# A change to a kernel

A Trainium2 kernel in raw Bass. Each change is traced through the code before it is run; then its result is given, and at the end why.

## The inputs

From the reference program:

~~~python
kernel_name = 'mk_prb_d1_jaxref_r8_5b882e'
~~~

The reference program's inputs, by name, type and shape:

~~~text
L0_attn_x: float32 [16, 256, 128]
L0_attn_Wq: float32 [128, 128]
L0_attn_bq: float32 [128]
L0_attn_Wk: float32 [128, 128]
L0_attn_bk: float32 [128]
L0_attn_Wv: float32 [128, 128]
L0_attn_bv: float32 [128]
L0_attn_Wo: float32 [128, 128]
L0_attn_bo: float32 [128]
L0_attn_phase_modulators: float32 [16, 16]
L0_attn_interference_weights: float32 [16]
L0_ffn_gate_w: float32 [8, 128]
L0_ffn_w1: float32 [8, 128, 512]
L0_ffn_b1: float32 [8, 512]
L0_ffn_w2: float32 [8, 512, 128]
L0_ffn_b2: float32 [8, 128]
~~~

## The kernel

This version passes the check below. Parts that the changes do not touch are left out, as marked.

~~~python
import numpy as np
import concourse.bass as bass
from concourse import mybir
from contextlib import ExitStack
def attention_and_experts(nc, x, Wq, bq, Wk, bk, Wv, bv, Wo, bo, phase, weights, gate_w, w1, b1, w2, b2, out):
    f32, bf16, i32 = mybir.dt.float32, mybir.dt.bfloat16, mybir.dt.int32
    ALU, ACT, AX = mybir.AluOpType, mybir.ActivationFunctionType, mybir.AxisListType
    ds = bass.ds
    BATCH, SEQ, D = x.shape
    W, H = phase.shape
    HD = D // H
    E, _, DFF = w1.shape
    P = 128
    TOK = BATCH * SEQ
    TILES = TOK // P
    QT = SEQ // P
    SIDES = 2
    SIDE_B = BATCH // SIDES
    SIDE_TILES = TILES // SIDES
    SIDE_TOK = TOK // SIDES
    UNITS = SIDES * H
    BLK = QT * SEQ
    COLS = SIDE_B * BLK
    BANK = 512
# ... lines 25 to 27 left out
    FCH = DFF // P
    SCALE = 1.0 / np.sqrt(HD)
# ... lines 30 to 38 left out
    OTW = (BANK // P) * GR
# ... lines 40 to 45 left out
    parts_dram = nc.dram_tensor("qk_parts", (2, SIDES, D, PARTS, SIDE_TOK), bf16, kind="Internal").ap()
    slots_dram = nc.dram_tensor("dispatched", (E * CAP + TOK, D), f32, kind="Internal").ap()
    expert_dram = nc.dram_tensor("expert_out", (E * CAP, D), f32, kind="Internal").ap()
    TB = BANK // P
    NQ = TOK // BANK
    NQ_SIDE = NQ // SIDES
    CHUNKS = 4
    CH = TILES // CHUNKS
    WH = W // 2
# ... lines 55 to 57 left out
    with ctx:
        def sb(name, shape, dt=f32):
            return ctx.enter_context(nc.sbuf_tensor(name, shape, dt))
        def sem(name):
            return ctx.enter_context(nc.semaphore(name))
        ident = sb("ident", [P, P])
# ... lines 64 to 69 left out
        wq_s, wk_s, wv_s, wo_s = (sb(n, [P, D]) for n in ("wq_s", "wk_s", "wv_s", "wo_s"))
        bq_s, bk_s = sb("bq_s", [P, 1]), sb("bk_s", [P, 1])
        bv_s, bo_s = sb("bv_s", [P, D]), sb("bo_s", [P, D])
        gw_s = sb("gw_s", [P, E])
        b1_s = sb("b1_s", [P, E, FCH])
        iw_s = sb("iw_s", [P, W])
        cw = sb("cw", [P, UNITS * W])
        base = sb("base", [P, TILES, D])
        xnT = sb("xnT", [P, TOK])
        heads = xnT
# ... lines 80 to 82 left out
        T = [sb(f"T{i}", [P, COLS]) for i in range(2)]
        Pr = [sb(f"Pr{i}", [P, COLS]) for i in range(RING)]
        work = sb("work", [P, 2 * CAP + 4 * DFF])
        PARTW = PARTS * BANK // 2
        part = [work[:, i * PARTW:(i + 1) * PARTW].bitcast(bf16).rearrange("p (i c) -> p i c", i=PARTS) for i in range(2)]
        part0 = [Pr[m // NQ_SIDE][:, (m % NQ_SIDE) * PARTW:(m % NQ_SIDE + 1) * PARTW].bitcast(bf16).rearrange("p (i c) -> p i c", i=PARTS)
                 for m in range(2 * NQ_SIDE)]
        rest = [work[:, 2 * PARTW + i * BANK:2 * PARTW + (i + 1) * BANK] for i in range(2)]
        e_x = [region[:, i * CAP:(i + 1) * CAP].rearrange("p (t d) -> p t d", d=D) for i in range(2)]
        e_h = region[:, 2 * CAP:2 * CAP + FCH * CAP].rearrange("p (f c) -> p f c", f=FCH)
# ... lines 93 to 104 left out
        pv_s = [sb(f"pv_s{i}", [P, BANK]) for i in range(2)]
# ... lines 106 to 117 left out
        banks = [ctx.enter_context(nc.psum_tensor(f"bank{i}", [P, BANK], f32)) for i in range(7)]
        bank_b = ctx.enter_context(nc.psum_tensor("bank_b", [P, 2 * BANK], bf16))
        pv_bank, tr_bank, sc_bank, x_bank = banks[0:2], banks[2], banks[3:5], banks[5:7]
# ... lines 121 to 127 left out
        def load_stack(sp, u, par, c0=0, n=SIDE_TOK, done=None):
# ... lines 129 to 131 left out
            to = slice(0, n) if done else slice(c0, c0 + n)
# ... lines 133 to 138 left out
        def store_parts(sp, m):
            n, kind = m // 2, m % 2
            col = (n % NQ_SIDE) * BANK
            src = part0[m] if n < NQ_SIDE else part[m % 2]
            sp.dma_start(parts_dram[kind, n // NQ_SIDE, :, :, col:col + BANK], src).then_inc(parts_out[m // 4 if n < NQ_SIDE else m % 2], 16)
        def v_to_tiles(n, bank):
            side, ts = n // NQ_SIDE, (n % NQ_SIDE) * TB
            size = H * SIDE_TILES * HD
            dst = Vall[:, side * size:(side + 1) * size].rearrange("p (h t d) -> p t h d", h=H, d=HD)
            return nc.vector.tensor_tensor(dst[:, ts:ts + TB, :, :], bank[:, :].rearrange("p (t h d) -> p t h d", h=H, d=HD),
                                           bv_s[:, :].rearrange("p (h d) -> p h d", d=HD).unsqueeze(1).to_broadcast([P, TB, H, HD]), ALU.add)
        setup = ExitStack()
        with setup:
            def ssem(name):
                return setup.enter_context(nc.semaphore(name))
            zeros = T[1][:, COLS - ZCOLS:COLS]
            phase_s = T[0][:, 0:W * H]
            ph = T[0][:, W * H:5 * W * H].rearrange("p (a b) -> p a b", a=4)
            stats = T[0][:, 1280:1280 + 6 * TILES].rearrange("p (t s) -> p t s", s=6)
            wsq = T[0][:, 2048:2048 + 2 * D]
            brow = T[0][0:1, 2560:2560 + 2 * D]
            bound = T[0][0:1, 3072:3072 + 4 * D]
            one = T[0][0:1, 3584:3588]
            gb_rows = T[1][0:E * FCH, 0:2 * P].rearrange("p (a b) -> p a b", a=2)
            one_root = T[1][:, 2 * P:2 * P + 1]
            x_in = [ssem(f"x_in{c}") for c in range(CHUNKS)]
            bias_in, root_table = ssem("bias_in"), ssem("root_table")
            wqk_in, w_in, zeroed, pool_const = ssem("wqk_in"), ssem("w_in"), ssem("zeroed"), ssem("pool_const")
            chain, pool_chain, var_ready, root_ready, rstd_ready, xn_ready = (ssem(n) for n in (
# ... lines 168 to 176 stand in the diff
                def _(sp):
                    xv = x.rearrange("b (t p) d -> p (b t) d", p=P)
                    for c in range(CHUNKS):
                        sp.dma_start(base[:, c * CH:(c + 1) * CH, :], xv[:, c * CH:(c + 1) * CH, :]).then_inc(x_in[c], 16)
                        if c == 0:
                            for dst, src in ((wq_s, Wq), (wk_s, Wk)):
                                sp.dma_start(dst[:, :], src).then_inc(wqk_in, 16)
                    sp.dma_start(phase_s, phase.rearrange("w h -> (w h)").partition_broadcast(P)).then_inc(small_in, 16)
                    sp.dma_start(brow[:, 0:D], bq.rearrange("(a d) -> a d", a=1)).then_inc(small_in, 16)
                    sp.dma_start(brow[:, D:2 * D], bk.rearrange("(a d) -> a d", a=1)).then_inc(small_in, 16)
                    sp.dma_start(iw_s[:, :], weights.partition_broadcast(P)).then_inc(small_in, 16)
                    sp.dma_start(bv_s[:, :], bv.partition_broadcast(P)).then_inc(small_in, 16)
                    sp.dma_start(bo_s[:, :], bo.partition_broadcast(P)).then_inc(small_in, 16)
                    sp.dma_start(gb_rows[0:E * FCH, 0, :], b1.rearrange("e (f p) -> (e f) p", p=P)).then_inc(small_in, 16)
                    sp.dma_start(gb_rows[0:E, 1, :], gate_w).then_inc(small_in, 16)
                    for dst, src in ((wv_s, Wv), (wo_s, Wo)):
# ... lines 193 to 197 left out
                    for m in range(2 * NQ_SIDE):
                        sp.wait_ge(part3, m + 1)
                        store_parts(sp, m)
                        if m == 5:
                            sp.wait_ge(pool_const, 13)
                            sp.wait_ge(parts_out[0], 16 * NQ_SIDE)
                            load_stack(sp, 0, 0, 0, SIDE_TOK // 2)
                    sp.wait_ge(parts_out[1], 16 * NQ_SIDE)
# ... lines 206 to 209 left out
                def _(pool):
                    pool.memset(one_col[:, :], 1.0).then_inc(root_table, 1)
                    pool.memset(zeros, 0.0).then_inc(const_ready, 1)
                    pool.memset(ident[:, :], 0.0).then_inc(pool_const, 1)
# ... lines 214 to 216 left out
                    for m in (ident, identb):
# ... lines 218 to 238 left out
                    def link(ins):
                        pool_steps[0] += 1
                        ins.then_inc(pool_chain, 1)
                        pool.wait_ge(pool_chain, pool_steps[0])
                    pool.wait_ge(wqk_in, 32)
                    nc.gpsimd.tensor_tensor(wsq[:, 0:D], wq_s[:, :], wq_s[:, :], ALU.mult).then_inc(w_squared, 1)
                    nc.gpsimd.tensor_tensor(wsq[:, D:2 * D], wk_s[:, :], wk_s[:, :], ALU.mult).then_inc(w_squared, 1)
                    pool.wait_ge(small_in, SMALL)
                    link(nc.gpsimd.tensor_scalar(ph[:, 0, :], phase_s, 1.0 / TWO_PI, 0.25, ALU.mult, ALU.add))
                    link(nc.gpsimd.tensor_scalar(ph[:, 1, :], ph[:, 0, :], ROUND, None, ALU.add))
                    link(nc.gpsimd.tensor_scalar(ph[:, 0, :], ph[:, 1, :], -ROUND, None, ALU.add))
                    for i, c in enumerate((C1, C2, C3)):
                        source, product, rest_ = ((phase_s, 1, 2), (ph[:, 2, :], 1, 3), (ph[:, 3, :], 1, 2))[i]
                        link(nc.gpsimd.tensor_scalar(ph[:, product, :], ph[:, 0, :], -c, None, ALU.mult))
# ... lines 253 to 265 stand in the diff
                    root(0)
                    root(1)
                    def copy_xT(n):
                        act.wait_ge(xT_made, n + 1)
                        nc.scalar.activation(xnT[:, n * BANK:(n + 1) * BANK], banks[n % 2][:, :], ACT.Copy).then_inc(xT_copied, 1)
                    def first_part(m):
                        act.wait_ge(proj, m + 1)
                        nc.scalar.activation(part0[m][:, 0, :], banks[2 + m % 4][:, :], ACT.Identity,
                                             bias=(bq_s, bk_s)[m % 2][:, :]).then_inc(part1, 1)
                    def second_part(m):
                        act.wait_ge(rest1, m + 1)
                        nc.scalar.activation(part0[m][:, 1, :], rest[m % 2], ACT.Copy).then_inc(part2, 1)
                    copy_xT(0)
                    act.wait_ge(bias_in, 32)
                    for m in range(2 * NQ_SIDE):
                        first_part(m)
                        if m % 2 == 0 and m // 2 + 1 < NQ_SIDE:
                            copy_xT(m // 2 + 1)
# ... lines 284 to 291 stand in the diff
                    nc.scalar.activation(ph[:, 2, :], ph[:, 1, :], ACT.Sin).then_inc(sine, 1)
                @block.vector
                def _(dve):
                    count = [0]
                    def link(ins):
                        count[0] += 1
                        ins.then_inc(chain, 1)
                        dve.wait_ge(chain, count[0])
                    def moments(c):
                        dve.wait_ge(x_in[c], 16)
                        for t in range(c * CH, (c + 1) * CH):
                            ins = nc.vector.bn_stats(stats[:, t, :], base[:, t, :])
                        link(ins)
                        for t in range(c * CH, (c + 1) * CH):
                            ins = nc.vector.bn_aggr(mv[:, t, :], stats[:, t, :])
# ... lines 307 to 314 stand in the diff
                        link(nc.vector.scalar_tensor_tensor(ln[:, 4, s], ln[:, 3, s], -0.5, ln[:, 0, s], ALU.mult, ALU.mult))
                        nc.vector.scalar_tensor_tensor(ln[:, 5, s], ln[:, 4, s], 1.5, ln[:, 2, s], ALU.add, ALU.mult).then_inc(rstd_ready, 1)
                    def normalise(c):
                        inverse_root(c)
                        dve.wait_ge(rstd_ready, c + 1)
                        for t in range(c * CH, (c + 1) * CH):
                            nc.vector.tensor_scalar(xn[:, t, :], base[:, t, :], mv[:, t, 0:1], ln[:, 5, t:t + 1],
                                                    ALU.subtract, ALU.mult).then_inc(xn_ready, 1)
                    for c in range(2):
                        moments(c)
                    for c in range(2):
                        normalise(c)
                    def rest_of(m):
                        dve.wait_ge(part1, m + 1)
                        if m >= 2:
                            dve.wait_ge(part3, m - 1)
                        nc.vector.scalar_tensor_tensor(rest[m % 2], banks[2 + m % 4][:, :], (bq_s, bk_s)[m % 2][:, :],
                                                       part0[m][:, 0, :], ALU.add, ALU.subtract).then_inc(rest1, 1)
# ... lines 333 to 341 stand in the diff
                            third_part(m - 1)
# ... lines 343 to 352 stand in the diff
                    link(nc.vector.tensor_tensor(brow, bound[:, 0:2 * D], bound[:, 2 * D:4 * D], ALU.add))
                    link(nc.vector.reduce_max(one[:, 0:2], brow.rearrange("a (k p) -> a k p", p=D), AX.X))
# ... lines 355 to 371 stand in the diff
                        pe.wait_ge(xn_ready, (n + 1) * TB)
                        if n >= 2:
                            pe.wait_ge(xT_copied, n - 1)
                        for i in range(TB):
                            ins = nc.tensor.transpose(banks[n % 2][:, i * P:(i + 1) * P], xn[:, n * TB + i, :], ident[:, :])
                        ins.then_inc(xT_made, 1)
                    pe.wait_ge(const_ready, 3)
                    turn_x(0)
                    pe.wait_ge(wqk_in, 32)
                    for n in range(NQ_SIDE):
                        pe.wait_ge(xT_copied, n + 1)
                        for kind, w in enumerate((wq_s, wk_s)):
                            m = 2 * n + kind
                            if m >= 4:
                                pe.wait_ge(rest1, m - 3)
                            nc.tensor.matmul(banks[2 + m % 4][:, :], w[:, :], xnT[:, n * BANK:(n + 1) * BANK],
                                             start=True, stop=True).then_inc(proj, 1)
                            if kind == 0 and n + 1 < NQ_SIDE:
                                turn_x(n + 1)
# ... lines 391 to 409 stand in the diff
                return att.enter_context(nc.semaphore(name))
            rows_in = [asem(f"rows_in{i}") for i in range(2)]
            ROWS = PARTS * 16
            sc_made, sc_read = asem("sc_made"), asem("sc_read")
            split, nm_turned, nm_copied = asem("split"), asem("nm_turned"), asem("nm_copied")
# ... lines 415 to 421 stand in the diff
                "route", "gate_in", "gate_exp", "mask_ready", "index_ready"))
            scattered, gathered, pool_comb, base_ready = asem("scattered"), [asem(f"gathered{c}") for c in range(CHUNKS)], asem("pool_comb"), asem("base_ready")
            fc_in = [asem(f"fc_in{i}") for i in range(2)]
            fc_out, h_ready, stored0 = asem("fc_out"), asem("h_ready"), asem("stored0")
            QK1 = 3 * NQ_SIDE
            C0 = QK1 + 1
            V0 = C0 + 2
            V1 = NQ_SIDE
            EI = 2 + 2 * FCH + CT
            X0 = V0 + V1
            XO = X0 + E * EI
            def pool_side1(pool):
                for t in range(SIDE_TILES, TILES):
                    nc.gpsimd.tensor_scalar(xn[:, t, :], base[:, t, :], mv[:, t, 0:1], ln[:, 5, t:t + 1],
                                            ALU.subtract, ALU.mult).then_inc(xn1_ready, 1)
            def pe_side1(pe, w):
                if w < QK1:
                    c, what = w // 3, w % 3
                    n = NQ_SIDE + c
                    if w >= 2:
                        pe.wait_ge(x_read, w - 1)
                    if what == 0:
                        pe.wait_ge(xn1_ready, (c + 1) * TB)
                        for q in range(TB):
                            ins = nc.tensor.transpose(x_bank[w % 2][:, q * P:(q + 1) * P], xn[:, n * TB + q, :], ident[:, :])
                    else:
                        pe.wait_ge(x_read, 3 * c + 1)
                        ins = nc.tensor.matmul(x_bank[w % 2][:, :], (wq_s, wk_s)[what - 1][:, :], xnT[:, n * BANK:(n + 1) * BANK],
                                               start=True, stop=True)
                    ins.then_inc(x_made, 1)
                else:
                    if w == QK1:
                        pe.wait_ge(x_read, QK1 - 1)
                    share = TILES // (W - QK1)
                    for t in range((w - QK1) * share, (w - QK1 + 1) * share):
                        ins = nc.tensor.matmul(x_bank[QK1 % 2][:, t * E:(t + 1) * E], xnT[:, t * P:(t + 1) * P], gw_s[:, :], start=True, stop=True)
                    if w == W - 1:
                        ins.then_inc(x_made, 1)
            def dve_side1(dve, w):
# ... lines 461 to 468 left out
                n = NQ_SIDE + c
# ... lines 470 to 475 left out
                if what == 0:
                    nc.vector.tensor_copy(xnT[:, n * BANK:(n + 1) * BANK], x_bank[w % 2][:, :]).then_inc(x_read, 1)
# ... lines 478 to 480 left out
                dve.wait_ge(parts_out[j % 2], 16 * (NQ_SIDE + j // 2))
# ... lines 482 to 485 left out
            PARTS1 = 2 * NQ_SIDE
            SIDE1_EARLY = 6
            def sp_side1(sp, i0, i1):
                for i in range(i0, i1):
                    sp.wait_ge(side_parts, i + 1)
                    store_parts(sp, 2 * NQ_SIDE + i)
# ... lines 492 to 500 left out
            def pe_v1(pe, w):
                if w >= W - 2 * V1:
                    k, part_ = (w - (W - 2 * V1)) // 2, w % 2
                    i = V0 + k
                    pe.wait_ge(x_read, i - 1)
                    for q in range(part_ * TB // 2, (part_ + 1) * TB // 2):
                        t = (NQ_SIDE + k) * TB + q
                        ins = nc.tensor.matmul(x_bank[i % 2][:, q * D:(q + 1) * D], xnT[:, t * P:(t + 1) * P], wv_s[:, :], start=True, stop=True)
                    if part_:
                        ins.then_inc(x_made, 1)
            def dve_v1(dve, w):
                if w >= W - 2 * V1 and w % 2:
                    k = (w - (W - 2 * V1)) // 2
                    dve.wait_ge(x_made, V0 + k + 1)
                    v_to_tiles(NQ_SIDE + k, x_bank[(V0 + k) % 2]).then_inc(x_read, 1)
            def dve_routing(dve, w):
# ... lines 517 to 519 left out
                def link(ins):
                    n[0] += 1
                    ins.then_inc(route, 1)
                    dve.wait_ge(route, n[0])
# ... lines 524 to 526 left out
                if w == 4:
# ... lines 528 to 531 left out
                    link(nc.vector.scalar_tensor_tensor(g[2], g[0], 0.0, order8[:, :].unsqueeze(1).to_broadcast(te), ALU.is_ge, ALU.mult))
# ... lines 533 to 548 left out
                if w == 12:
                    link(nc.vector.tensor_tensor(g[5], g[2], g[4], ALU.add))
                    link(nc.vector.tensor_tensor(g[2], g[5], g[3], ALU.mult))
                    link(nc.vector.reduce_sum(r[:, 4, :], g[2], AX.X))
                if w == 13:
                    link(nc.vector.tensor_tensor(g[5], g[3], ebase[:, :].unsqueeze(1).to_broadcast(te), ALU.mult))
# ... lines 555 to 557 left out
                if w == 14:
# ... lines 559 to 561 left out
                    link(nc.vector.tensor_tensor(r[:, 9, :], r[:, 8, :], r[:, 6, :], ALU.mult))
                    link(nc.vector.tensor_tensor(r[:, 8, :], r[:, 9, :], token_row[:, :], ALU.add))
                if w == 15:
                    nc.vector.tensor_copy(idx_scatter[:, :], r[:, 8, :]).then_inc(index_ready, 1)
                    link(nc.vector.tensor_tensor(r[:, 9, :], r[:, 7, :], r[:, 6, :], ALU.mult))
                    nc.vector.tensor_copy(idx_gather[:, :], r[:, 9, :]).then_inc(index_ready, 1)
                    nc.vector.tensor_tensor(r[:, 0, :], r[:, 3, :], r[:, 6, :], ALU.mult).then_inc(index_ready, 1)
            links = {4: 2, 5: 2, 6: 2, 7: 2, 8: 2, 9: 2, 10: 2, 11: 2, 12: 3, 13: 4, 14: 5, 15: 1}
            ROUTED = [sum(links.get(v, 0) for v in range(w)) for w in range(W)]
# ... lines 571 to 573 left out
            def pool_scatter(pool, c):
                if c == 0:
                    pool.wait_ge(index_ready, 3)
                for t in range(c * CH, (c + 1) * CH):
# ... lines 578 to 589 left out
            def pe_expert(pe, e, pair_e, par, w):
# ... lines 591 to 596 left out
                if w < 2:
                    for t in range(w * TB, min(CT, (w + 1) * TB)):
                        ins = nc.tensor.transpose(bank[:, (t % TB) * P:(t % TB + 1) * P], e_x[par][:, t, :], ident[:, :])
                elif w < 2 + 2 * FCH:
# ... lines 601 to 605 left out
                else:
                    t = w - 2 - 2 * FCH
                    if t == 0:
                        pe.wait_ge(x_read, e * EI + (X0 + 2 + 2 * FCH))
                    for f in range(FCH):
                        ins = nc.tensor.matmul(bank[:, 0:D], e_h[:, f, t * P:(t + 1) * P], e_w2[par][:, f, :], start=f == 0, stop=f == FCH - 1)
                ins.then_inc(x_made, 1)
            def dve_expert(dve, e, par, w):
# ... lines 614 to 620 left out
                elif w < 2 + 2 * FCH:
                    f, half = (w - 2) // 2, (w - 2) % 2
                    ins = nc.vector.tensor_scalar(e_h[:, f, half * HC:(half + 1) * HC], bank[:, 0:HC],
                                                  b1_s[:, :, :].rearrange("p e f -> p (e f)")[:, ds(e * FCH + f, 1)], 0.0, ALU.add, ALU.max)
                else:
                    t = w - 2 - 2 * FCH
# ... lines 627 to 630 left out
            def pool_combine(pool, c):
                if c == 0:
                    pool.wait_ge(fc_out, 16 * (E + 1))
                s = slice(c * CH, (c + 1) * CH)
                got = region[:, :].rearrange("p (t d) -> p t d", d=D)
                for t in range(c * CH, (c + 1) * CH):
                    pool.indirect_dma_start(out=got[:, t, :], out_offset=None, in_=expert_dram,
                                            in_offset=bass.IndirectOffsetOnAxis(ap=idx_gather[:, t:t + 1], axis=0)).then_inc(gathered[c], 16)
                nc.gpsimd.tensor_tensor(base[:, s, :], base[:, s, :], bo_s[:, :].unsqueeze(1).to_broadcast([P, CH, D]),
                                        ALU.add).then_inc(pool_comb, 1)
                pool.wait_ge(gathered[c], 16 * CH)
                nc.gpsimd.tensor_tensor(got[:, s, :], got[:, s, :], over(r[:, 0, s], D), ALU.mult).then_inc(pool_comb, 1)
# ... lines 643 to 645 left out
            hT0 = region[:, 0:BANK]
            OUT_STEPS = W // 2
            def pe_output(pe, n, w):
                i = XO + 2 * n
                if w == 0:
                    pe.wait_ge(x_read, i)
                    for q in range(TB):
                        ins = nc.tensor.transpose(x_bank[0][:, q * P:(q + 1) * P], hv[:, n * TB + q, :], ident[:, :])
# ... lines 654 to 670 left out
            def sp_output(sp):
                for n in range(NQ_SIDE):
                    sp.wait_ge(x_read, XO + 2 * n + 2)
                    sp.dma_start(ov[:, n * TB:(n + 1) * TB, :], base[:, n * TB:(n + 1) * TB, :]).then_inc(stored0, 16)
                sp.wait_ge(stored0, 16 * NQ_SIDE)
# ... lines 676 to 680 left out
            BEFORE = 3 * SIDE_B
            EARLY = SIDE_B // 2
            T0_NO = SIDE_B + EARLY
            def pair_no(u, kind, two_ahead=True):
                if isinstance(u, int) and u == 0:
                    return BEFORE + (0 if kind else SIDE_B)
                return BEFORE + 2 * SIDE_B * u + (SIDE_B if kind and two_ahead else 0)
            def pe_scores(pe, no, par, p, rr):
                pe.wait_ge(sc_read, no + p + 1)
                for qt in range(QT):
                    ins = nc.tensor.matmul(sc_bank[rr][:, qt * SEQ:(qt + 1) * SEQ], Qs[par][0:PROD, ds(p * SEQ + qt * P, P)],
                                           Ks[par][0:PROD, ds(p * SEQ, SEQ)], start=True, stop=True)
                ins.then_inc(sc_made, 1)
            def dve_scores(dve, no, par, p, rr):
                dve.wait_ge(sc_made, no + p + 1)
                nc.vector.reduce_max(negmax[par][:, ds(p * QT, QT)], sc_bank[rr][:, :].rearrange("p (t k) -> p t k", k=SEQ),
# ... lines 697 to 702 stand in the diff
                ins.then_inc(sc_made, 1)
            def dve_transposed(dve, no, par, p, rr):
                dve.wait_ge(sc_made, no + p + 1)
                nc.vector.tensor_copy(T[par][:, ds(p * BANK, BANK)], sc_bank[rr][:, :]).then_inc(sc_read, 1)
            def dve_split(dve, no, u, par):
                n = SIDE_TILES
                dve.wait_ge(sc_read, no + SIDE_B + 2)
                dve.wait_ge(nm_turned, u + 1)
                nc.vector.tensor_copy(nm_parts[:, 0:n], negmax[par][:, :]).then_inc(split, 1)
# ... lines 712 to 727 left out
            def pe_products(pe, u, par, g, rr):
# ... lines 729 to 731 left out
                for half in range(2):
                    for kt in range(QT):
                        for j in range(GR):
                            blk = (2 * j + half) * QT + kt
                            ins = nc.tensor.matmul(pv_bank[rr][VC * j:VC * (j + 1), half * SEQ:(half + 1) * SEQ], Vst[par][:, blk, :],
                                                   Pr[rr][:, blk * SEQ:(blk + 1) * SEQ], start=kt == 0, stop=kt == QT - 1)
                ins.then_inc(pv_done, 1)
            def dve_products(dve, g, rr):
                dve.wait_ge(pv_done, g + 1 + 2)
                dve.wait_ge(turned, g + 1)
                nc.vector.tensor_copy(pv_s[rr][:, :], pv_bank[rr][:, :]).then_inc(pv_copied, 1)
            def pe_turn(pe, g, rr):
                pe.wait_ge(pv_copied, g + 1 + 2)
                pe.wait_ge(turned_copied, g + 1)
                for q in range(BANK // P):
                    ins = nc.tensor.transpose(tr_bank[:, q * P:(q + 1) * P], pv_s[rr][:, q * P:(q + 1) * P], ident[:, :])
# ... lines 748 to 753 left out
            def dve_row_sums(dve, u, half):
                dve.wait_ge(turned_copied, W * u + WH * (half + 1) + 1)
                row_sums = OT[half][:, :].rearrange("p (a c) -> p a c", c=OC)[:, :, HD:OC]
                nc.vector.reciprocal(rsum[half][:, :].rearrange("p (a b) -> p a b", b=1), row_sums).then_inc(rsum_ready, 1)
            def act_step(act, g, par, rr):
                act.wait_ge(pv_done, g + 1)
                nc.scalar.activation(Pr[rr][:, :], T[par][:, :], ACT.Exp, scale=cw[:, ds(g, 1)]).then_inc(exp_done, 1)
            def sum_half(eng, ops, step, first, u, half):
                a = WH * OTW
                eng.wait_ge(rsum_ready, 2 * u + half + 1)
                ops.tensor_tensor(gain[:, :].rearrange("p (w a) -> p w a", a=OTW), rsum[half][:, :].rearrange("p (w a) -> p w a", a=OTW),
                                  over(iw_s[:, half * WH:(half + 1) * WH], OTW), ALU.mult).then_inc(step, 1)
                eng.wait_ge(step, first + 1)
                o = OT[half][:, :].rearrange("p (a c) -> p a c", c=OC)[:, :, 0:HD]
                ops.tensor_tensor(terms[:, 0:WH, :].rearrange("p w (a d) -> p (w a) d", d=HD), o, over(gain[:, :], HD),
                                  ALU.mult).then_inc(half_read, 1)
# ... lines 770 to 780 left out
                at = u * HD + (u // H) * (SIDE_TILES - 1) * D
                dst = heads[:, ds(at, (SIDE_TILES - 1) * D + HD)]
                dst = bass.AP(dst.tensor, dst.offset, [dst.ap[0], [D, BANK // P], [GR * D, GR], [1, HD]])
# ... lines 784 to 791 left out
            PHASES = ((A, 0, W // 4), (B, W // 4, 3 * W // 4), (C, 3 * W // 4, W))
            PHASES0 = ((D_, 0, 2), (B, 2, 2 + SIDE_B), (A, 2 + SIDE_B, W - 2), (C, W - 2, W))
            A_PAIRS = SIDE_B // (W // 4)
# ... lines 795 to 814 left out
                        unit(pair, par, PLAIN)
                for par in range(2):
                    unit(LAST, par, FINAL)
            def plain_tensor(pe):
                pe.sem_inc(pv_done, 2)
                pe.sem_inc(turned, 2)
                pe.sem_inc(nm_turned, 1)
                for u in range(2):
                    pe.wait_ge(stack_in[u], LOADS * (2 - u))
                    for p in range(SIDE_B):
# ... lines 825 to 831 stand in the diff
                    u = 2 * pair + par
                    two, one = kind != FINAL, kind != FINAL or par == 0
                    first = kind == FIRST and par == 0
                    def step(phase, w, k, rr):
                        g = u * W + w
                        pe_products(pe, u, par, g, rr)
                        if phase == A and two:
                            pe.wait_ge(stack_in[par], LOADS * (pair + 3 - par))
                            for c in range(A_PAIRS):
                                pe_scores(pe, pair_no(u, 0), par, k * A_PAIRS + c, c % 2)
                        if phase == B and one:
                            pe.wait_ge(rows_in[1 - par], ROWS * (pair + 1 + par))
                            pe_transposed(pe, pair_no(u, 1, two), 1 - par, k, rr)
# ... lines 845 to 852 left out
                        pe_turn(pe, g, rr)
                    def after(phase):
                        if phase == (A if first else B) and two:
                            pe_turn_max(pe, u + 2)
                    run_steps(step, after, first)
                units(pe, unit)
            def plain_vector(dve):
                dve.sem_inc(sc_read, 2)
                dve.sem_inc(pv_copied, 2)
                dve.sem_inc(turned_copied, 1)
                dve.sem_inc(nm_copied, 1)
# ... lines 864 to 871 stand in the diff
                def unit(pair, par, kind):
                    u = 2 * pair + par
                    two, one = kind != FINAL, kind != FINAL or par == 0
                    first = kind == FIRST and par == 0
                    def step(phase, w, k, rr):
                        g = u * W + w
                        dve_products(dve, g, rr)
                        if phase == A and two:
                            for c in range(A_PAIRS):
                                dve_scores(dve, pair_no(u, 0), par, k * A_PAIRS + c, c % 2)
                        if phase == B and one:
                            dve.wait_ge(exp_done, W * u + 1)
                            dve_transposed(dve, pair_no(u, 1, two), 1 - par, k, rr)
# ... lines 885 to 900 left out
                            halves[0] = 1
                        if phase == (A if first else B) and two:
                            dve_turn_max(dve, pair + 1, par)
                        if phase == C:
                            dve_row_sums(dve, u, 1)
                    run_steps(step, after, first)
                units(dve, unit)
                dve.wait_ge(pool_step, HALF_STEPS * (2 * UNITS - 1))
                sum_half(dve, nc.vector, last_half, 0, UNITS - 1, 1)
# ... lines 910 to 915 stand in the diff
                        act.wait_ge(sc_read, T0_NO + SIDE_B + 2)
                    elif kind == FINAL and par == 1:
                        act.wait_ge(sc_read, pair_no(u, 0) - SIDE_B + 2)
                    for half in range(2):
                        with act.Fori(0, WH // 2) as k:
                            for rr in range(2):
                                if not (kind == FIRST and par == 0) and not (kind == FINAL and par == 1):
                                    act.wait_ge(sc_read, pair_no(u, 0) + 2)
                                act_step(act, u * W + half * WH + 2 * k + rr, par, rr)
                        if kind == FIRST and par == 1 and half == 0:
                            act_gate(act)
                units(act, unit)
            def plain_gpsimd(pool):
                pool.sem_inc(half_read, 2)
                pool.wait_ge(exp_table, 1)
                pool.wait_ge(xn1_ready, SIDE_TILES)
                pool.sem_inc(fc_out, 16)
# ... lines 933 to 943 left out
                for u in range(H):
                    unit(u, u % 2)
                    stage_next(pool, u)
                with pool.Fori(H // 2, LAST) as pair:
# ... lines 948 to 952 left out
            def stage_next(pool, u):
                if u == H - 2:
                    pool.wait_ge(x_read, V0 + V1)
                stage_v(pool, u + 2, u % 2)
            def plain_sync(sp):
                for u in range(2):
                    load_rows(sp, u, u)
                def unit(u, par, e=None, next_expert=False):
                    sp.wait_ge(sc_made, pair_no(u, 0))
# ... lines 962 to 967 left out
                sp.wait_ge(sc_made, T0_NO + SIDE_B)
                load_stack(sp, 2, 0)
                sp_side1(sp, 0, SIDE1_EARLY)
                sp.wait_ge(sc_made, pair_no(0, 1) + SIDE_B)
# ... lines 972 to 996 left out
            g_raw, g_s, g_n, g_a, g_b, g_cos, g_y, g_p = (T[0][:, i * SEQ:(i + 1) * SEQ] for i in range(8))
            g_acc = T[0][:, 8 * SEQ:9 * SEQ]
            g_accT = T[0][:, 9 * SEQ:10 * SEQ]
            g_col = sb("g_col", [P, 4])
            g_in, g_start, g_scores, g_angle, g_sine, g_exp, g_sum, g_chain, g_turned, g_copied, g_out, g_done = (asem(n) for n in (
# ... lines 1002 to 1004 left out
            def general_tiles(eng, tile):
                with eng.Fori(0, UNITS) as u:
                    with eng.Fori(0, SIDE_B) as b:
                        tile(u, b, (u * SIDE_B + b) * QT)
            def general_sync(sp):
# ... lines 1010 to 1015 left out
                sp.wait_ge(g_in, LOADS * UNITS * SIDE_B)
            def general_tensor(pe):
                pe.sem_inc(g_scores, QT)
                def tile(u, b, n0):
                    for qt in range(QT):
                        n = n0 + qt
                        if qt == 0:
                            pe.wait_ge(g_in, (u * SIDE_B + b + 1) * LOADS)
                        pe.wait_ge(g_done, n + 1)
                        nc.tensor.matmul(banks[0][:, 0:SEQ], Qg[:, qt * P:(qt + 1) * P], Kg, start=True, stop=True).then_inc(g_scores, 1)
                        pe.wait_ge(g_sum, W * (n + 1))
                        for kt in range(QT):
                            ins = nc.tensor.transpose(banks[1][:, kt * P:(kt + 1) * P], g_acc[:, kt * P:(kt + 1) * P], ident[:, :])
                        ins.then_inc(g_turned, 1)
                        pe.wait_ge(g_copied, n + 1)
                        for kt in range(QT):
                            ins = nc.tensor.matmul(banks[2][:, 0:HD], g_accT[:, kt * P:(kt + 1) * P],
# ... lines 1033 to 1035 left out
            def general_scalar(act):
                def tile(u, b, n0):
                    for qt in range(QT):
                        with act.Fori(0, W) as w:
                            m = (n0 + qt) * W + w
# ... lines 1041 to 1045 left out
            def general_vector(dve):
                dve.sem_inc(g_done, 1)
                def tile(u, b, n0):
                    for qt in range(QT):
                        n = n0 + qt
                        dve.wait_ge(g_scores, n + 1 + QT)
                        nc.vector.tensor_copy(g_raw, banks[0][:, 0:SEQ]).then_inc(g_start, 1)
                        nc.vector.memset(g_acc, 0.0).then_inc(g_start, 1)
                        with dve.Fori(0, W) as w:
                            m = n * W + w
                            def link(k, ins):
                                ins.then_inc(g_chain, 1)
                                dve.wait_ge(g_chain, CHAIN * m + k)
                            dve.wait_ge(g_start, 2 * (n + 1))
                            link(1, nc.vector.tensor_scalar(g_s, g_raw, cw[:, ds(u * W + w, 1)], None, ALU.mult))
                            link(2, nc.vector.scalar_tensor_tensor(g_a, g_s, KERR, g_s, ALU.mult, ALU.mult))
                            link(3, nc.vector.tensor_scalar(g_n, g_a, 1.0 / TWO_PI, 0.25, ALU.mult, ALU.add))
                            link(4, nc.vector.tensor_scalar(g_b, g_n, ROUND, None, ALU.add))
                            link(5, nc.vector.tensor_scalar(g_n, g_b, -ROUND, None, ALU.add))
                            link(6, nc.vector.scalar_tensor_tensor(g_b, g_n, -C1, g_a, ALU.mult, ALU.add))
                            link(7, nc.vector.scalar_tensor_tensor(g_a, g_n, -C2, g_b, ALU.mult, ALU.add))
                            link(8, nc.vector.scalar_tensor_tensor(g_b, g_n, -C3, g_a, ALU.mult, ALU.add))
# ... lines 1068 to 1070 left out
                            link(10, nc.vector.tensor_tensor(g_y, g_s, g_cos, ALU.mult))
# ... lines 1072 to 1074 left out
                            link(13, nc.vector.tensor_tensor(g_col[:, 3:4], g_col[:, 2:3], iw_s[:, ds(w, 1)], ALU.mult))
                            nc.vector.scalar_tensor_tensor(g_acc, g_p, g_col[:, 3:4], g_acc, ALU.mult, ALU.add).then_inc(g_sum, 1)
                            dve.wait_ge(g_sum, m + 1)
                        dve.wait_ge(g_turned, n + 1)
                        nc.vector.tensor_copy(g_accT, banks[1][:, 0:SEQ]).then_inc(g_copied, 1)
                        dve.wait_ge(g_out, n + 1)
                        first = u * HD + (u // H) * (SIDE_TILES - 1) * D + (b * QT + qt) * D
                        nc.vector.tensor_copy(heads[:, ds(first, HD)], banks[2][:, 0:HD]).then_inc(g_done, 1)
# ... lines 1083 to 1103 left out
            def all_general_tensor(pe):
                for w in range(W):
                    pe_side1(pe, w)
                for w in range(W):
                    pe_routing(pe, w)
                for w in range(W):
# ... lines 1110 to 1115 left out
                pe.wait_ge(g_done, UNITS * SIDE_B * QT + 1)
                for n in range(NQ_SIDE):
# ... lines 1118 to 1122 left out
            def all_general_vector(dve):
                for w in range(W):
                    dve_side1(dve, w)
                for w in range(W):
                    dve_routing(dve, w)
                for w in range(W):
# ... lines 1129 to 1134 left out
                for n in range(NQ_SIDE):
                    for w in range(OUT_STEPS):
                        dve_output(dve, n, w)
            def all_general_gpsimd(pool):
                pool.sem_inc(fc_out, 16)
# ... lines 1140 to 1161 left out
        with fin:
            def fsem(name):
                return fin.enter_context(nc.semaphore(name))
            hT = [T[1][:, i * BANK:(i + 1) * BANK] for i in range(2)]
# ... lines 1166 to 1170 left out
            with nc.Block() as block:
                @block.tensor
                def _(pe):
                    def project(n):
# ... lines 1175 to 1177 left out
                        for i in range(TB):
                            ins = nc.tensor.matmul(banks[2 + n % 2][:, i * D:(i + 1) * D], hT[n % 2][:, i * P:(i + 1) * P],
                                                   wo_s[:, :], start=True, stop=True)
                        ins.then_inc(o_made, 1)
                    for n in range(N):
                        if n >= 2:
                            pe.wait_ge(h_copied, n - 1)
                        for i in range(TB):
                            t = T0 + n * TB + i
                            ins = nc.tensor.transpose(banks[n % 2][:, i * P:(i + 1) * P],
                                                      hv[:, t, :], ident[:, :])
# ... lines 1189 to 1193 left out
                def _(act):
                    for n in range(N):
# ... lines 1196 to 1198 left out
                        nc.scalar.activation(hT[n % 2], banks[n % 2][:, :], ACT.Copy).then_inc(h_copied, 1)
                @block.vector
                def _(dve):
                    for n in range(N):
                        dve.wait_ge(o_made, n + 1)
                        b = base[:, T0 + n * TB:T0 + (n + 1) * TB, :]
                        nc.vector.tensor_tensor(b, b, banks[2 + n % 2][:, :].rearrange("p (t d) -> p t d", d=D), ALU.add).then_inc(o_added, 1)
# ... lines 1206 to 1231 left out
~~~

## The check

Each version is built for the chip and then run in the instruction-level simulator with its race detector on. The run must end, and the outputs must be finite and agree with the reference within bounds. A version can fail by a data race, a semaphore race, a deadlock, NaN or inf, wrong values, a read of memory that it has not written, or a refusal by the build. The simulator fills memory that was never written with NaN and refuses most reads of bytes that still belong to an earlier tile. The race detector takes semaphore waits and drains, with what follows from them, as order. Queue order serves between TensorE's matmuls and transposes, except in the row-tile case below; on another engine it does not order a compute instruction's write after an earlier compute instruction's read, whatever the distance. It also counts as data races, when nothing orders them, two engines on one PSUM bank and 32-partition quadrant, reads included; two matmuls from different row tiles of one tiling mode into one bank and quadrant; and two Pool instructions in which different Q7 cores both read or both write the same 16 partitions, the cores being counted from each operand's start partition. A wait on an engine's compute instruction covers its earlier compute instructions. Most reads of SBUF or PSUM bytes last written under another tensor's name are refused, padding included.

## Change 1, to the kernel above

~~~diff
--- before.py
+++ after.py
@@ -168,9 +168,9 @@
                 "chain", "pool_chain", "var_ready", "root_ready", "rstd_ready", "xn_ready"))
             xT_made, xT_copied = ssem("xT_made"), ssem("xT_copied")
             proj, part1, rest1, part2, part3 = (ssem(n) for n in ("proj", "part1", "rest1", "part2", "part3"))
-            v_made, v_copied = ssem("v_made"), ssem("v_copied")
+            v_made = ssem("v_made")
             angle, sine = ssem("angle"), ssem("sine")
-            gb_turned, gb_copied = ssem("gb_turned"), ssem("gb_copied")
+            gb_turned = ssem("gb_turned")
             w_squared, norms_made, norms_ready = ssem("w_squared"), ssem("norms_made"), ssem("norms_ready")
             with nc.Block() as block:
                 @block.sync
@@ -253,13 +253,20 @@
                         link(nc.gpsimd.tensor_tensor(ph[:, rest_, :], ph[:, product, :], source, ALU.add))
                     link(nc.gpsimd.tensor_scalar(ph[:, 0, :], ph[:, 2, :], np.pi / 2, np.pi, ALU.add, ALU.min))
                     nc.gpsimd.tensor_scalar(ph[:, 1, :], ph[:, 0, :], -np.pi, None, ALU.max).then_inc(angle, 1)
+                    nc.gpsimd.tensor_scalar(iw_s[:, :], iw_s[:, :], 1.0 / W, None, ALU.mult)
+                    pool.wait_ge(sine, 1)
+                    link(nc.gpsimd.tensor_scalar(ph[:, 0, :], ph[:, 2, :], SCALE, None, ALU.mult))
+                    scaled, cosine = (ph[:, i, :].rearrange("p (w h) -> p w h", w=W) for i in (0, 2))
+                    for side in range(SIDES):
+                        c_side = cw[:, side * H * W:(side + 1) * H * W].rearrange("p (h w) -> p w h", w=W)
+                        nc.gpsimd.tensor_tensor(c_side, scaled, cosine, ALU.mult)
                 @block.scalar
                 def _(act):
                     act.dma_start(bq_s[:, :], bq.rearrange("(d a) -> d a", a=1)).then_inc(bias_in, 16)
                     act.dma_start(bk_s[:, :], bk.rearrange("(d a) -> d a", a=1)).then_inc(bias_in, 16)
-                    def root(c):
-                        act.wait_ge(var_ready, c + 1)
-                        s = slice(c * CH, (c + 1) * CH)
+                    def root(c, n=1):
+                        act.wait_ge(var_ready, c + n)
+                        s = slice(c * CH, (c + n) * CH)
                         nc.scalar.activation(ln[:, 1, s], ln[:, 0, s], ACT.Sqrt).then_inc(root_ready, 1)
                     act.wait_ge(root_table, 1)
                     nc.scalar.activation(one_root, one_col[:, :], ACT.Sqrt)
@@ -284,8 +291,10 @@
                         if m:
                             second_part(m - 1)
                     second_part(2 * NQ_SIDE - 1)
-                    root(2)
-                    root(3)
+                    act.wait_ge(gb_turned, 1)
+                    nc.scalar.activation(b1_s[:, :, :].rearrange("p e f -> p (e f)"), banks[0][:, 0:E * FCH], ACT.Copy)
+                    nc.scalar.activation(gw_s[:, :], banks[0][:, E * FCH:E * FCH + E], ACT.Copy)
+                    root(2, 2)
                     act.wait_ge(norms_made, 1)
                     nc.scalar.activation(bound[:, 0:2 * D], banks[6][0:1, 0:2 * D], ACT.Sqrt, scale=float(D)).then_inc(norms_ready, 1)
                     act.wait_ge(angle, 1)
@@ -307,8 +316,8 @@
                         link(ins)
                         s = slice(c * CH, (c + 1) * CH)
                         nc.vector.tensor_scalar(ln[:, 0, s], mv[:, s, 1], EPS, None, ALU.add).then_inc(var_ready, 1)
-                    def inverse_root(c):
-                        s = slice(c * CH, (c + 1) * CH)
+                    def inverse_root(c, n=1):
+                        s = slice(c * CH, (c + n) * CH)
                         dve.wait_ge(root_ready, c + 1)
                         link(nc.vector.reciprocal(ln[:, 2, s], ln[:, 1, s]))
                         link(nc.vector.tensor_tensor(ln[:, 3, s], ln[:, 2, s], ln[:, 2, s], ALU.mult))
@@ -333,9 +342,6 @@
                     def third_part(m):
                         dve.wait_ge(part2, m + 1)
                         nc.vector.tensor_tensor(part0[m][:, 2, :], rest[m % 2], part0[m][:, 1, :], ALU.subtract).then_inc(part3, 1)
-                    def v_copies(n):
-                        dve.wait_ge(v_made, n + 1)
-                        v_to_tiles(n, banks[3 + n % 2]).then_inc(v_copied, 1)
                     for m in range(2 * NQ_SIDE):
                         rest_of(m)
                         if m:
@@ -343,10 +349,10 @@
                     third_part(2 * NQ_SIDE - 1)
                     moments(2)
                     moments(3)
-                    v_copies(0)
-                    v_copies(1)
-                    inverse_root(2)
-                    inverse_root(3)
+                    for n in range(NQ_SIDE):
+                        dve.wait_ge(v_made, n + 1)
+                        v_to_tiles(n, banks[2 + n])
+                    inverse_root(2, 2)
                     dve.wait_ge(norms_ready, 1)
                     dve.wait_ge(small_in, SMALL)
                     link(nc.vector.scalar_tensor_tensor(bound[:, 2 * D:4 * D], brow, -1.0, brow, ALU.mult, ALU.max))
@@ -355,17 +361,6 @@
                     link(nc.vector.tensor_tensor(one[:, 2:3], one[:, 0:1], one[:, 1:2], ALU.mult))
                     link(nc.vector.tensor_scalar(one[:, 3:4], one[:, 2:3], SCALE * HD, S_PLAIN, ALU.mult, ALU.is_lt))
                     link(nc.vector.tensor_copy(flag[:, :], one[:, 3:4]))
-                    v_copies(2)
-                    v_copies(3)
-                    dve.wait_ge(gb_turned, 1)
-                    nc.vector.tensor_copy(b1_s[:, :, :].rearrange("p e f -> p (e f)"), banks[5][:, 0:E * FCH]).then_inc(gb_copied, 1)
-                    nc.vector.tensor_copy(gw_s[:, :], banks[5][:, E * FCH:E * FCH + E]).then_inc(gb_copied, 1)
-                    dve.wait_ge(sine, 1)
-                    for side in range(SIDES):
-                        c_side = cw[:, side * H * W:(side + 1) * H * W].rearrange("p (h w) -> p w h", w=W)
-                        sin_v = ph[:, 2, :].rearrange("p (w h) -> p w h", w=W)
-                        nc.vector.scalar_tensor_tensor(c_side, sin_v, SCALE, sin_v, ALU.mult, ALU.mult)
-                    link(nc.vector.tensor_scalar(iw_s[:, :], iw_s[:, :], 1.0 / W, None, ALU.mult))
                 @block.tensor
                 def _(pe):
                     def turn_x(n):
@@ -391,19 +386,15 @@
                     pe.wait_ge(w_squared, 2)
                     nc.tensor.matmul(banks[6][0:1, 0:2 * D], one_col[:, :], wsq, start=True, stop=True).then_inc(norms_made, 1)
                     pe.wait_ge(w_in, 32)
+                    pe.wait_ge(rest1, 2 * NQ_SIDE)
                     for n in range(NQ_SIDE):
-                        if n >= 2:
-                            pe.wait_ge(v_copied, n - 1)
-                        else:
-                            pe.wait_ge(rest1, 2 * NQ_SIDE - 2 + n)
                         for i in range(TB):
                             t = n * TB + i
-                            ins = nc.tensor.matmul(banks[3 + n % 2][:, i * D:(i + 1) * D], xnT[:, t * P:(t + 1) * P], wv_s[:, :], start=True, stop=True)
+                            ins = nc.tensor.matmul(banks[2 + n][:, i * D:(i + 1) * D], xnT[:, t * P:(t + 1) * P], wv_s[:, :], start=True, stop=True)
                         ins.then_inc(v_made, 1)
                     pe.wait_ge(small_in, SMALL)
-                    pe.wait_ge(rest1, 2 * NQ_SIDE)
-                    nc.tensor.transpose(banks[5][:, 0:E * FCH], gb_rows[:, 0, :], ident[0:E * FCH, 0:E * FCH])
-                    nc.tensor.transpose(banks[5][:, E * FCH:E * FCH + E], gb_rows[0:E, 1, :], ident[0:E, 0:E]).then_inc(gb_turned, 1)
+                    nc.tensor.transpose(banks[0][:, 0:E * FCH], gb_rows[:, 0, :], ident[0:E * FCH, 0:E * FCH])
+                    nc.tensor.transpose(banks[0][:, E * FCH:E * FCH + E], gb_rows[0:E, 1, :], ident[0:E, 0:E]).then_inc(gb_turned, 1)
         att = ExitStack()
         with att:
             def asem(name):
@@ -415,7 +406,7 @@
             v_staged, exp_done, pv_done, pv_copied, turned, turned_copied = (asem(n) for n in (
                 "v_staged", "exp_done", "pv_done", "pv_copied", "turned", "turned_copied"))
             rsum_ready, half_read, summed, pool_step = asem("rsum_ready"), asem("half_read"), asem("summed"), asem("pool_step")
-            last_half, exp_table = asem("last_half"), asem("exp_table")
+            last_half, exp_table, t0_copied = asem("last_half"), asem("exp_table"), asem("t0_copied")
             x_made, x_read = asem("x_made"), asem("x_read")
             xn1_ready, part_step, side_parts = asem("xn1_ready"), asem("part_step"), asem("side_parts")
             route, gate_in, gate_exp, mask_ready, index_ready = (asem(n) for n in (
@@ -697,6 +688,8 @@
                                      AX.X, negate=True).then_inc(sc_read, 1)
             def pe_transposed(pe, no, par, p, rr):
                 pe.wait_ge(sc_read, no + p + 1)
+                transposed_products(par, p, rr)
+            def transposed_products(par, p, rr):
                 for kt in range(QT):
                     ins = nc.tensor.matmul(sc_bank[rr][:, kt * SEQ:(kt + 1) * SEQ], Ks[par][0:STACK, ds(p * SEQ + kt * P, P)],
                                            Qs[par][0:STACK, ds(p * SEQ, SEQ)], start=True, stop=True)
@@ -825,7 +818,11 @@
                         if u == 1 and p == EARLY:
                             pe.wait_ge(rows_in[0], ROWS)
                             for q in range(SIDE_B):
-                                pe_transposed(pe, T0_NO, 0, q, q % 2)
+                                if q % 2 == 0 and q:
+                                    pe.wait_ge(t0_copied, q // 2)
+                                else:
+                                    pe.wait_ge(sc_read, T0_NO + q // 2 + q % 2 + 1)
+                                transposed_products(0, q, q % 2)
                         pe_scores(pe, 2 * SIDE_B if u and p >= EARLY else SIDE_B * u, u, p, p % 2)
                     pe_turn_max(pe, u)
                 def unit(pair, par, kind):
@@ -864,8 +861,10 @@
                 for u in range(2):
                     for p in range(SIDE_B):
                         if u == 1 and p == EARLY:
-                            for q in range(SIDE_B):
+                            for q in range(1, SIDE_B, 2):
                                 dve_transposed(dve, T0_NO, 0, q, q % 2)
+                            dve.wait_ge(t0_copied, SIDE_B // 2)
+                            dve.sem_inc(sc_read, SIDE_B // 2)
                         dve_scores(dve, 2 * SIDE_B if u and p >= EARLY else SIDE_B * u, u, p, p % 2)
                     dve_split(dve, 2 * SIDE_B * u, u, u)
                     dve_turn_max(dve, 0, u)
@@ -910,6 +909,9 @@
                 dve.wait_ge(summed, UNITS)
             def plain_scalar(act):
                 nc.scalar.activation(gain[:, 0:1], one_col[:, :], ACT.Exp).then_inc(exp_table, 1)
+                for q in range(0, SIDE_B, 2):
+                    act.wait_ge(sc_made, T0_NO + q + 1)
+                    nc.scalar.activation(T[0][:, q * BANK:(q + 1) * BANK], sc_bank[0][:, :], ACT.Copy).then_inc(t0_copied, 1)
                 def unit(pair, par, kind):
                     u = 2 * pair + par
                     if kind == FIRST and par == 0:
~~~

### Trace

**Step 1. Hunks.**
- Setup semaphores `v_copied` and `gb_copied` are removed.
- Pool gains the `iw_s` scaling, a wait on `sine`, `ph[:,0]`, and two writes of `cw`.
- `root(c, n)` is generalised. ACT waits on `gb_turned`, copies bank 0 to `b1_s` and `gw_s`, then runs `root(2, 2)`.
- DVE: `inverse_root(2, 2)`; four V copies from banks 2..5 before the norm work; its gate, bias, `cw` and `iw_s` writes are removed.
- PE: one `rest1` wait, V into `banks[2 + n]`, gate and bias transposes into bank 0.
- Attention: new semaphore `t0_copied`; `transposed_products` is split out; PE, DVE and ACT share the early T[0] copies, ACT the even ones and DVE the odd ones.

**Step 2. Sizes.** A bank holds QT·SEQ = 512 columns, so SEQ = 256 and QT = 2. `links` ends at 15, so W = 16. Phase B has 8 steps, one per pair, so SIDE_B = 8. Then SIDE_TILES = 16, NQ_SIDE = 4, EARLY = 4 and T0_NO = 12.

**Step 3. Banks 2..5 for V.** Earlier users are projections m = 0..7 in `banks[2 + m % 4]`, read by ACT `first_part` and DVE `rest_of`. `pe.wait_ge(rest1, 2 * NQ_SIDE)` requires `rest_of(7)`, which waited on part1 >= 8. Both readers of all four banks have finished. Each V bank is written once and read after `v_made` n+1, so no reuse wait is missing after `v_copied` goes. While DVE reads bank 2, PE writes bank 3: no shared bank.

**Step 4. `bv_s` before the `small_in` wait on DVE?** `v_to_tiles` reads `bv_s`, and the DVE wait on `small_in` comes later. In the old order `v_copies(0)` also preceded it, reached through `v_made` and `w_in`. Lines 193 to 197, beside the Wv load, are left out. The new path keeps `pe.wait_ge(w_in, 32)` and strengthens the `rest1` wait, so all four copies have at least the ordering that copy 0 had. The diff loses nothing here.

**Step 5. Bank 0 for gate and bias.** Its last setup use is `turn_x(2)`, read by `copy_xT(2)`. PE waited on xT_copied up to 4 in the projection loop. ACT reads after `gb_turned`, set on the second transpose; the Trainium skill on TensorE says matmuls complete in program order, which covers the first. Output is fp32 in an fp32 bank, and both operands start at partition 0, as before. PE writes no more banks in this block.

**Step 6. Can the new ACT wait close a cycle?** `gb_turned` needs rest1 = 8, w_in, small_in and w_squared. DVE reaches rest1 = 8 with ACT's first and second parts, which precede the new wait. Norms and V wait for nothing later on ACT. No cycle.

**Step 7. Roots.** `root(2, 2)` waits on var_ready >= 4, which moments 2 and 3 supply. It increments root_ready once, to 3; `inverse_root(2, 2)` waits for 3. `rstd_ready` ends at 3, and its only waits are `normalise(0)` and `normalise(1)`. The slice is 16:32, both chunks. Counts agree.

**Step 8. Pool tail.** `ph[:,0]` was last read by the instruction that increments `angle`. ACT's Sin waited on `angle`, and Pool waits on `sine`, so the overwrite is ordered. `ph[:,2]` is written by ACT and covered by the same wait. The scaled product is linked before `c_side` reads it. The value is (SCALE·s)·s, as before. The two `cw` halves are disjoint. All operands are SBUF, starting at partition 0, so no core crosses partitions. `iw_s` was waited on through `small_in`.

**Step 9. Does anything cover the last Pool writes?** The two `cw` writes carry no increment; formerly the DVE `link` at the tail covered them. Their readers sit in the next Block. The printed lines do not show the exit code. The cross-block design, such as `Vall` and `ln` written in setup and read in attention by other engines, relies on a Block boundary that joins engines. Whether it drains is unseen here, so a small risk stays.

**Step 10. `sc_read` up to T0.** It starts at 2; u = 0 adds 8; u = 1, p = 0..3 adds 4; total 14.
- q = 0 waits 13: score 10, last in bank 0, is read.
- q = 1 waits 14: score 11 is read.
- q = 2, 4, 6 wait t0_copied 1, 2, 3: ACT has read q − 2 in bank 0.
- q = 3, 5, 7 wait 15, 16, 17: DVE has read q − 2 in bank 1.

ACT waits sc_made 13, 15, 17, 19, matching q = 0, 2, 4, 6. DVE waits 14, 16, 18, 20. Each bank has one reader, so ACT and DVE never share one. T[0] columns are disjoint, and the copies are fp32.

**Step 11. After T0.** DVE brings `sc_read` to 18, waits t0_copied >= 4, then `dve.sem_inc(sc_read, SIDE_B // 2)` gives 22, the former total. Score p = 4 waits 16+4+1 = 21; p = 5 waits 22.

Can `sem_inc` overtake the q = 7 copy? The Trainium skill on PSUM says that a sequencer increment need not wait for a datapath instruction. Then the value goes 17, 21, 22. At 21, PE writes bank 0, whose reader q = 6 finished through t0_copied = 4. Bank 1 needs 22, which requires the q = 7 copy as well. Without the +4 the value stops at 18, so neither threshold is met early. The next DVE read has to wait for sc_made 21, after PE passed 21.

**Step 12. Exp on T[0].** ACT waits sc_read >= 22: all four odd DVE copies plus the `sem_inc`, which followed t0_copied = 4. ACT's own even writes are thus ordered before its reads. The next DVE increment, for score 20, comes after q = 7 on the engine, so 22 cannot be reached without it.

**Step 13. Semaphore race?** The wait for 22 may be completed by either of the two unordered arrivals, but both are always needed. Earlier waits up to 17 are ordered before both, since q = 7 is made only after PE passed 17. The wait for 21 always needs the +4. A strict detector might object to the unordered pair; no printed line decides that.

**Step 14. Progress in attention.** ACT's T0 loop comes before its units and needs only PE. PE needs DVE's odd reads and ACT's even reads. `exp_table` is still incremented first. No cycle.

**Step 15. Weighing.** Data and counts hold everywhere traced. The riskiest access is PE's score p = 5 over bank 1 after T0, closed by its wait for 22. Leftover risks are the `sem_inc` beside the q = 7 increment, then the unsignalled `cw` writes at the Block end. The forecast is a pass.

Verdict before the run: it passes the check (chance of passing: 77 in 100).

### Result

The version passed the check.

## Why change 1 passed

A near version failed with a semaphore race:

~~~text
SemaphoreRace: Activation (I-6766) increments semaphore 139:sc_read from 17 to 21 and is not ordered after PE (I-1114)'s wait for it >= 17, which can be met by DVE (I-7550) (incremented it to 17) and also by this update: on hardware the wait may pass after either.
~~~

From that version to this one:

~~~diff
--- before.py
+++ after.py
@@ -864,4 +864,6 @@
                             for q in range(1, SIDE_B, 2):
                                 dve_transposed(dve, T0_NO, 0, q, q % 2)
+                            dve.wait_ge(t0_copied, SIDE_B // 2)
+                            dve.sem_inc(sc_read, SIDE_B // 2)
                         dve_scores(dve, 2 * SIDE_B if u and p >= EARLY else SIDE_B * u, u, p, p % 2)
                     dve_split(dve, 2 * SIDE_B * u, u, u)
@@ -911,6 +913,4 @@
                     act.wait_ge(sc_made, T0_NO + q + 1)
                     nc.scalar.activation(T[0][:, q * BANK:(q + 1) * BANK], sc_bank[0][:, :], ACT.Copy).then_inc(t0_copied, 1)
-                act.wait_ge(t0_copied, SIDE_B // 2)
-                act.sem_inc(sc_read, SIDE_B // 2)
                 def unit(pair, par, kind):
                     u = 2 * pair + par
~~~

The fragile place is PE's wait before q = 7, `sc_read` >= 12 + 3 + 1 + 1 = 17. It should mean that DVE has copied q = 5 out of bank 1.

In the near version ACT ran `act.sem_inc(sc_read, SIDE_B // 2)` after its own q = 6 copy. That copy needs only `sc_made` 19, and PE makes q = 6 before it waits for 17. So ACT's +4 was not ordered after that wait. The message names this: ACT's 17 to 21 against PE's wait, which DVE's step to 17 can also meet. On another schedule (not run) the value goes 16 to 20, and PE overwrites bank 1 under DVE's q = 5 read.

Here `dve.sem_inc(sc_read, SIDE_B // 2)` follows the q = 7 `dve_transposed`, whose `sc_made` >= 20 is reached only after PE passed 17. `dve.wait_ge(t0_copied, SIDE_B // 2)` keeps the even copies covered. The total is 14 + 4 + 4 = 22, and the later waits for 21 and 22 both need the +4.

The rule behind the message: an increment that could also meet a wait must be ordered after it, or after the increments that the wait counted.

On a chip. No chip run of this version is shown, and a pass in the simulator leaves that open.

The trace in hindsight. Steps 10 to 13 decided it, above all step 13's remark that q = 7 is made only after PE passed 17; this is the order the near version lacked. Recounted: waits 13 and 14, then 15, 16, 17; ACT's `sc_made` 13, 15, 17, 19; DVE's 14, 16, 18, 20. The pass settles, for the checker only, step 13's doubt over the q = 7 increment beside the `sem_inc`, and step 9's doubt over the Block end. Step 4 rested on left-out lines, and step 9 on unprinted Block exit code.

To carry over. When part of the reads behind one counting semaphore moves to another engine and a bulk increment makes up the count, check that the increment is ordered after every earlier wait it could meet, or after the increments that wait counted, not only that the total is right.
